# Two conv-attention blocks with GroupNorm, depthwise convolutions and linear attention

A Trainium2 kernel in raw Bass, and a series of changes to it. Each change is traced through the code, then its result is given.

The kernel runs two attention blocks over sixteen 16-by-16 images taken as eight pairs, with one hand-written instruction stream per engine. TensorE does transposes, projections and the banded convolution products in eight PSUM banks; ScalarE evacuates banks and applies scales, exponentials and tanh; VectorE does statistics, softmax terms, masks and transposes; GPSIMD builds the convolution bands in the four slots of `tband`. The second phase is a loop of steps on TensorE, ScalarE and VectorE in which the end of block 0 overlaps the start of block 1, followed by a 48-group convolution whose operands are split into high and low parts. Ordering between engines is by counting semaphores: a producer raises a count on completion, and consumers wait for a count derived from the pair or group index. Ring slots, PSUM banks and some SBUF bytes serve several purposes in turn, so the waits also guard reuse.

## The inputs

The reference program's inputs, by name, type and shape:

~~~text
x: float32 [16, 128, 16, 16]
L0_conv_g_norm: float32 [128]
L0_conv_q_w1: float32 [128, 128]
L0_conv_q_dw: float32 [128, 1, 3, 3]
L0_conv_k_w1: float32 [128, 128]
L0_conv_k_dw: float32 [128, 1, 3, 3]
L0_conv_v_w1: float32 [128, 128]
L0_conv_v_dw: float32 [128, 1, 3, 3]
L0_conv_out_w: float32 [128, 128]
L0_conv_g_out: float32 [128]
L1_conv_w_qkv: float32 [384, 128]
L1_conv_w_dw: float32 [384, 1, 5, 5]
L1_conv_w_pw: float32 [384, 8, 1, 1]
L1_conv_w_proj: float32 [128, 256]
L1_conv_bn_gamma: float32 [128]
L1_conv_bn_beta: float32 [128]
L1_conv_bn_mean: float32 [128]
L1_conv_bn_var: float32 [128]
~~~

## The kernel

This version passes the check below. Parts that the changes do not touch are left out, as marked.

~~~python
from contextlib import ExitStack
import concourse.bass as bass
from concourse import mybir
F32 = mybir.dt.float32
F32R = mybir.dt.float32r
I32 = mybir.dt.int32
ALU = mybir.AluOpType
ACT = mybir.ActivationFunctionType
AX = mybir.AxisListType
P = 128
C = 128
B, HH, WW = 16, 16, 16
NPOS = HH * WW
PAIRS = B // 2
PC = 2 * NPOS
XL, XH = 4, 4
CG = 8
NG = 3 * C // CG
GT = C // CG
HD0 = 16
HD1 = 8
NH1 = C // HD1
K0, K1 = 3, 5
PITCH0 = WW + K0 // 2
PITCH1 = WW + K1 // 2
PAD = 16
FRONT1 = 11
EARLY = 2
GN1 = ((0, 2, 8), (2, 5, 11), (5, 8, 14))
TSLOTS = 4
EPS = 1e-5
ATT_EPS = 1e-15
RSQRT_MAGIC = 1597463007.0
NEWTON = 3
def conv_blocks_kernel(nc, x, g_norm, q_w1, q_dw, k_w1, k_dw, v_w1, v_dw, out_w, g_out,
                       w_qkv, w_dw, w_pw, w_proj, bn_gamma, bn_beta, bn_mean, bn_var, out):
    ctx = ExitStack()
    with ctx:
        def sb(name, shape, dt=F32):
            return ctx.enter_context(nc.sbuf_tensor(name, shape, dt))
        def sem(name):
            return ctx.enter_context(nc.semaphore(name))
# ... lines 43 to 91 left out
        dwst0 = cflat[0:CG, W0 + 13 * C:W0 + 13 * C + NG * K0 * K0]
        dwst1 = cflat[0:CG, W0 + 17 * C:W0 + 17 * C + NG * K1 * K1]
        with nc.sbuf_tensor("rings", [P, 5, 2, PC], F32) as rings:
            ring_a, ring_b, ring_c, ring_d, ring_e = (rings[:, n] for n in range(5))
        band_parts = sb("band_parts", [P, TSLOTS, 2, K1 * C], F32R)
        with nc.sbuf_tensor("taps0", [P, NG * K0 * PITCH0], F32) as taps0:
            pass
        cin_parts = sb("cin_parts", [P, TSLOTS, 2, B * HH], F32R)
        bank = [ctx.enter_context(nc.psum_tensor(f"bank{n}", [P, 512], F32)) for n in range(8)]
        gn_sums = bank[0], bank[4], bank[7]
        s_x = [sem(f"x_quarter{n}_loaded") for n in range(4)]
        s_w0 = sem("block0_weights_loaded")
        s_w = sem("other_weights_loaded")
        s_dw = sem("taps_loaded")
        s_zero = sem("tap_rows_zeroed")
        s_z0 = sem("tap_rows0_ready")
        s_z1 = sem("tap_rows1_ready")
        s_t0 = sem("taps0_shifted")
        s_t1 = sem("taps1_shifted")
# ... lines 111 to 170 left out
        block = ctx.enter_context(nc.Block())
        def tile(t, xl):
            return t[:, xl * P:(xl + 1) * P]
        def image(t, b):
            return t.rearrange("p (n y b) -> p n y b", b=2, y=HH)[:, :, :, b]
        def image3(t, b):
            return t.rearrange("p (l h y b) -> p l h y b", l=XL, h=XH, b=2)[:, :, :, :, b]
        def natural(t):
            return t.rearrange("p (y h l) -> p l h y", h=XH, l=XL)
        def head_q(h):
            return cpos[:, 0, :, :, h * HD0:(h + 1) * HD0].rearrange("p i x d -> p (i x) d")
# ... lines 182 to 199 left out
        def _(pool):
            g = nc.gpsimd
            links = [0]
            def link(ins):
                links[0] += 1
                ins.then_inc(s_pool, 1)
                pool.wait_ge(s_pool, links[0])
# ... lines 207 to 210 left out
            def block_diagonal(m, w):
                mw = m[:, :].rearrange("p (n w) -> p n w", w=w)
                link(g.affine_select(out=mw, in_=mw, compare_op=ALU.is_ge, fill=0.0, base=0,
                                     pattern=[[-w, P // w], [0, w]], channel_multiplier=1))
                return g.affine_select(out=mw, in_=mw, compare_op=ALU.is_ge, fill=0.0, base=w - 1,
                                       pattern=[[w, P // w], [0, w]], channel_multiplier=-1)
# ... lines 217 to 245 left out
            with pool.Fori(0, NG // TSLOTS) as it:
                for j in range(TSLOTS):
                    pool.wait_ge(s_grp, it * TSLOTS + (j + 1))
                    src = d0[:, bass.ds(it * TSLOTS + j, 1), :, 0:WW].rearrange("p g k n -> p (g k) n")
                    g.tensor_tensor(out=tband[:, j, 0:K0 * C].rearrange("p (k x o) -> p k x o", k=K0, o=CG),
                                    in0=src.unsqueeze(3).broadcast_to([P, K0, WW, CG]),
                                    in1=mask_c[:, :].unsqueeze(1).unsqueeze(1).broadcast_to([P, K0, WW, CG]),
                                    op=ALU.mult).then_inc(s_tb, 1)
            def mask_v(i, ready):
                for b in range(2):
                    last = g.tensor_scalar(ring_v[:, i % 2, b, :, 0:C], cpos[:, 2, i], mask_b[:, b:b + 1], 1.0,
                                           ALU.mult, ALU.mult)
                last.then_inc(ready, 1)
# ... lines 259 to 266 left out
            pool.wait_ge(s_t1, 16 * WW)
            pool.wait_ge(s_wte, 2)
            d1 = taps1[:, :].rearrange("p (h t k n) -> p h t k n", t=3, k=K1, n=PITCH1)
            pwv = pw[:, :, :].rearrange("p (h t) o -> p h t o", t=3)
            for t in range(3):
                with pool.Fori(0, GT // TSLOTS) as it:
                    for j in range(TSLOTS):
                        pool.wait_ge(s_lo, it * TSLOTS + (t * GT + j + 1))
                        src = d1[:, bass.ds(it * TSLOTS + j, 1), t, :, 0:WW].rearrange("p h k n -> p (h k) n")
                        w = pwv[:, bass.ds(it * TSLOTS + j, 1), t, :]
                        g.tensor_tensor(out=tband[:, j, :].rearrange("p (k x o) -> p k x o", k=K1, o=CG),
                                        in0=src.unsqueeze(3).broadcast_to([P, K1, WW, CG]),
                                        in1=w.unsqueeze(1).broadcast_to([P, K1, WW, CG]),
                                        op=ALU.mult).then_inc(s_tb, 1)
            pool.wait_ge(s_ce, 2 + NG)
            for i in range(PAIRS):
                pool.wait_ge(s_kv, PAIRS + i - 1)
                mask_v(i, s_v1)
        @block.scalar
        def _(act):
# ... lines 287 to 306 left out
            a.activation(w0t[:, :], bank[0][:, 0:3 * C], ACT.Copy, scale=vecs[:, 0:1])
            a.mul(owt[:, :], bank[0][:, 3 * C:4 * C], 0.5).then_inc(s_wte, 1)
            def normed(n, src, dst):
                act.wait_ge(s_ln, n + 1)
                for xl in range(XL):
                    last = a.activation(tile(dst, xl), tile(src, xl), ACT.Identity,
                                        scale=ln_s[:, n % 2, xl:xl + 1], bias=ln_b[:, n % 2, xl:xl + 1])
                last.then_inc(s_nrm, 1)
            def xg(i):
                if i >= 2:
                    act.wait_ge(s_xgt, i - 1)
                for b in range(2):
                    n = 2 * i + b
                    last = a.activation(image3(ring_a[:, i % 2, :], b), natural(xin[:, n * NPOS:(n + 1) * NPOS]),
                                        ACT.Identity, scale=gn_s[:, n:n + 1], bias=gn_b[:, n:n + 1])
                last.then_inc(s_xg, 1)
            def front_normed(i):
                if i >= 2:
                    act.wait_ge(s_nrm_t, i - 1)
                normed(i, bank[i % 2][:, :], ring_b[:, i % 2, :])
            def xn(i):
                act.wait_ge(s_nrm_t, i + 1)
                if i >= 2:
                    act.wait_ge(s_qkv, 3 * (i - 1))
                a.copy(ring_c[:, i % 2, :], bank[2 + i % 2][:, :]).then_inc(s_xn, 1)
            act.wait_ge(s_gn, 1)
            xg(0)
            for step in range(PAIRS + 2):
                if step + 1 < PAIRS:
                    if step + 1 == PAIRS // 2:
                        act.wait_ge(s_gn, 2)
                    xg(step + 1)
                if 0 <= step - 2 < PAIRS:
                    xn(step - 2)
                if 0 <= step - 1 < PAIRS:
                    front_normed(step - 1)
            act.wait_ge(s_wt, 2)
            a.copy(w1t[:, :], bank[4][:, 0:3 * C])
            a.copy(pw[:, :, :].rearrange("p g c -> p (g c)"), bank[2][:, 0:3 * C])
            a.copy(wpt[:, :, :].rearrange("p t c -> p (t c)"), bank[3][:, 0:2 * C]).then_inc(s_wte, 1)
            for h in range(C // HD0):
                for b in range(2):
                    last = a.copy(image3(xres[:, h, :], b), natural(xin[:, (2 * h + b) * NPOS:(2 * h + b + 1) * NPOS]))
                last.then_inc(s_xp, 1)
                act.wait_ge(s_qs, h + 1)
                a.activation(head_q(h), head_q(h), ACT.Exp).then_inc(s_qe, 1)
            def k_exp(i):
                act.wait_ge(s_kn, i + 1)
                if i >= 2:
                    act.wait_ge(s_kt, i - 1)
                for b in range(2):
                    n = 2 * i + b
                    last = a.activation(image(ring_a[:, i % 2, :], b), image(bank[0][:, :], b), ACT.Exp,
                                        bias=kneg[:, n:n + 1], accum_out=ksum[:, n:n + 1])
                last.then_inc(s_ke, 1)
            def q_out(i):
                if i >= 2:
                    act.wait_ge(s_o, i - 1)
                a.copy(ring_b[:, i % 2, :], bank[1][:, :]).then_inc(s_qc, 1)
            def k_out(i):
                act.wait_ge(s_kt, i + 1)
                if i >= 2:
                    act.wait_ge(s_cx, i - 1)
                a.copy(ring_c[:, i % 2, :], bank[2][:, :]).then_inc(s_kp, 1)
            def tanh(i):
                act.wait_ge(s_o, i + 1)
                if i >= 2:
                    act.wait_ge(s_pr, i - 1)
                a.activation(ring_d[:, i % 2, :], bank[4][:, :], ACT.Tanh, scale=0.5).then_inc(s_th, 1)
            def z_normed(i):
                if i >= 2:
                    act.wait_ge(s_zt, i - 1)
                normed(PAIRS + i, bank[5 + i % 2][:, :], ring_e[:, i % 2, :])
            def xg1(i):
                act.wait_ge(s_gn, 3 + [i < i1 for i0, i1, _ in GN1].index(True))
                act.wait_ge(s_kt, PAIRS) if i < 2 else act.wait_ge(s_qkv, 3 * PAIRS + 3 * (i - 1))
                for b in range(2):
                    n = 2 * i + b
                    last = a.activation(image(ring_a[:, i % 2, :], b), image(xres[:, i, :], b),
                                        ACT.Identity, scale=gn_s[:, n:n + 1], bias=gn_b[:, n:n + 1])
                last.then_inc(s_xg1, 1)
            def front1(i):
                act.wait_ge(s_cin, 3 * PAIRS + 3 * i + 1)
                act.wait_ge(s_o, PAIRS) if i < 2 else act.wait_ge(s_qt1, i - 1)
                a.activation(ring_b[:, i % 2, :], bank[0][:, :], ACT.Relu).then_inc(s_q1, 1)
                act.wait_ge(s_cin, 3 * PAIRS + 3 * i + 2)
                act.wait_ge(s_cx, PAIRS) if i < 2 else act.wait_ge(s_kv, i - 1)
                a.activation(ring_c[:, i % 2, :], bank[1][:, :], ACT.Relu).then_inc(s_k1, 1)
                act.wait_ge(s_cin, 3 * PAIRS + 3 * i + 3)
                for b in range(2):
                    last = a.activation(ring_v[:, i % 2, b, :, 0:C],
                                        bank[2][:, :].rearrange("p (x c) -> p x c", x=XL),
                                        ACT.Copy, scale=mask_b[:, b:b + 1])
                last.then_inc(s_v1, 1)
            def q_out1(n):
                act.wait_ge(s_qt1, n + 1)
                act.wait_ge(s_pr, PAIRS) if n < 2 else act.wait_ge(s_num, n - 1)
                a.activation(ring_d[:, n % 2, :].rearrange("p (b n y) -> p b n y", b=2, y=HH),
                             bank[3][:, :].rearrange("p (n y b) -> p b n y", b=2, y=HH),
                             ACT.Copy if n < PAIRS else ACT.Relu).then_inc(s_qc1, 1)
            def half_out(i):
                act.wait_ge(s_ot, i + 1)
                a.copy(half0[:, i, :], bank[7][:, :]).then_inc(s_half, 1)
            def high_parts(g):
                if g < TSLOTS:
                    act.wait_ge((s_qt1, s_kv, s_num, s_ot)[g], PAIRS)
                else:
                    act.wait_ge(s_grp, NG + g + 1)
                act.wait_ge(s_cin, 6 * PAIRS)
                a.copy(cin_parts[:, g % TSLOTS, 0, :], cin[:, g, :])
                act.wait_ge(s_tb, NG + g + 1)
                a.copy(band_parts[:, g % TSLOTS, 0, :], tband[:, g % TSLOTS, :]).then_inc(s_hi, 1)
            for step in range(FRONT1 + PAIRS + 4):
                if 0 <= step - 3 < PAIRS:
                    tanh(step - 3)
                if 0 <= step - 1 < PAIRS:
                    q_out(step - 1)
                if 0 <= step - 5 < PAIRS:
                    z_normed(step - 5)
                if 0 <= step - 1 < PAIRS:
                    k_out(step - 1)
                if step < PAIRS:
                    k_exp(step)
                n = step - FRONT1
                if 0 <= n - 1 < PAIRS:
                    q_out1(n - 1)
                if 0 <= n - 4 < PAIRS:
                    half_out(n - 4)
                if 0 <= n < PAIRS:
                    front1(n)
                if 0 <= n + 1 < PAIRS:
                    xg1(n + 1)
                if 0 <= n - PAIRS - 1 < EARLY:
                    high_parts(n - PAIRS - 1)
            for g in range(EARLY, NG):
                high_parts(g)
            def k_relu(i):
                act.wait_ge(s_kv, PAIRS + i - 1)
                a.activation(ring_c[:, i % 2, :], cpos[:, 1, i].rearrange("p x c -> p (x c)"),
                             ACT.Relu).then_inc(s_k1, 1)
            def half1_out(i):
                act.wait_ge(s_ot, PAIRS + i + 1)
                if i >= 2:
                    act.wait_ge(s_fin, i - 1)
                a.copy(ring_a[:, i % 2, :], bank[7][:, :]).then_inc(s_half, 1)
            def y_out(i):
                act.wait_ge(s_y, i + 1)
                if i >= 2:
                    act.wait_ge(s_out[i % 2], 16 * (i // 2))
                for b in range(2):
                    last = a.copy(natural(ring_b[:, i % 2, b * NPOS:(b + 1) * NPOS]), image3(xres[:, i, :], b))
                last.then_inc(s_yp, 1)
# ... lines 459 to 468 left out
        def _(dve):
            v = nc.vector
            links = [0]
            def link(ins, meanwhile=None):
                links[0] += 1
                n = links[0]
                ins.then_inc(s_chain, 1)
                if meanwhile:
                    meanwhile.pop(0)()
                dve.wait_ge(s_chain, n)
            def rsqrt(dst, var, n, work=None):
                w, y, t = newt[:, 0, 0:n], newt[:, 1, 0:n], newt[:, 2, 0:n]
                link(v.tensor_scalar(w, var, EPS, None, ALU.add), work)
                link(v.tensor_scalar(y.bitcast(I32), w.bitcast(I32), -0.5, RSQRT_MAGIC, ALU.mult, ALU.add), work)
                for k in range(NEWTON):
                    link(v.tensor_tensor(t, y, y, ALU.mult), work)
                    link(v.scalar_tensor_tensor(out=t, in0=t, scalar=-0.5, in1=w, op0=ALU.mult, op1=ALU.mult), work)
                    link(v.scalar_tensor_tensor(out=y if k < NEWTON - 1 else dst, in0=t, scalar=1.5, in1=y,
                                                op0=ALU.add, op1=ALU.mult), work)
            def tap_rows():
                dve.wait_ge(s_dw, 16 * 4)
                for n, (zrow, st, ks, pitch, ready) in enumerate(((zrow0, dwst0, K0, PITCH0, s_z0),
                                                                  (zrow1, dwst1, K1, PITCH1, s_z1))):
                    dve.wait_ge(s_zero, n + 1)
                    rows = zrow[:, PAD:PAD + NG * ks * pitch].rearrange("c (r n) -> c r n", n=pitch)
                    v.tensor_copy(rows[:, :, 0:ks],
                                  st.rearrange("c (r k) -> c r k", k=ks)[:, :, ::-1]).then_inc(ready, 1)
            def small_masks():
                v.tensor_reduce(mask_c[:, :], ident[:, :].rearrange("p (j o) -> p o j", o=CG), op=ALU.add, axis=AX.X)
                link(v.tensor_reduce(mask_b[:, :], ident[:, :].rearrange("p (h y b) -> p b h y", h=XH, b=2),
                                     op=ALU.add, axis=AX.XY))
                for s in range(2):
                    for xl in range(XL):
                        last = v.tensor_copy(ring_v[:, s, :, xl, C], mask_b[:, :])
                last.then_inc(s_mask, 1)
            def fold_batchnorm():
                dve.wait_ge(s_w, 16 * 8)
                for t in range(3):
                    v.tensor_copy(pwrep[:, t], pwst[:, t, :].unsqueeze(1).broadcast_to([P, WW, CG]))
                rsqrt(bn_inv[:, :], vecs[:, 5:6], 1)
                link(v.tensor_tensor(bn_bias[:, :], bn_inv[:, :], vecs[:, 2:3], ALU.mult))
                v.tensor_scalar(wproj, wproj, bn_bias[:, :], None, ALU.mult).then_inc(s_bnw, 1)
                link(v.tensor_tensor(bn_inv[:, :], bn_bias[:, :], vecs[:, 4:5], ALU.mult))
                v.tensor_tensor(bn_bias[:, :], vecs[:, 3:4], bn_inv[:, :], ALU.subtract)
            def gn_aggregate(c, b0, n):
                for b in range(b0, b0 + n):
                    last = v.bn_aggr(gmv[:, b, :], gstats[:, b, :])
                last.then_inc(s_gnv, 1)
            def gn_variance(c, b0, n, ps):
                m, d = gtmp[:, 0, 0:n], gtmp[:, 1, 0:n]
                dve.wait_ge(s_gnp, 2 * c + 1)
                dve.wait_ge(s_gnv, 2 * c + 1)
                link(v.tensor_copy(m, ps[:, 0:n]))
                link(v.tensor_tensor(d, gmv[:, b0:b0 + n, 0], m, ALU.subtract))
                link(v.tensor_tensor(d, d, d, ALU.mult))
                v.tensor_tensor(gmv[:, b0:b0 + n, 1], gmv[:, b0:b0 + n, 1], d, ALU.add).then_inc(s_gnv, 1)
            def gn_scale(c, b0, n, ps, work=None):
                dve.wait_ge(s_gnp, 2 * c + 2)
                link(v.tensor_copy(gtmp[:, 2, 0:n], ps[:, B:B + n]))
                rsqrt(gn_s[:, b0:b0 + n], gtmp[:, 2, 0:n], n, work)
                v.scalar_tensor_tensor(out=gn_b[:, b0:b0 + n], in0=gtmp[:, 0, 0:n], scalar=-1.0,
                                       in1=gn_s[:, b0:b0 + n], op0=ALU.mult, op1=ALU.mult).then_inc(s_gn, 1)
            def tile_stats(n, src, xl):
                if xl == 0:
                    if n >= 1:
                        dve.wait_ge(s_lmv, n)
                    dve.wait_ge(s_xgt, n + 1) if n < PAIRS else dve.wait_ge(s_pr, n - PAIRS + 1)
                return v.bn_stats(lstats[:, xl, :], tile(src, xl))
            def moments(n, src, work, begun=0):
                for xl in range(begun, XL):
                    last = tile_stats(n, src, xl)
                link(last, work)
                if n >= 2:
                    dve.wait_ge(s_ln, n - 1)
                for xl in range(XL):
                    last = v.bn_aggr(lmv[:, n % 2, xl, :], lstats[:, xl, :])
                last.then_inc(s_lmv, 1)
            def conv_in(t, i, ps):
                v.transpose(cin[:, t * GT:(t + 1) * GT, 32 * i:32 * i + 32],
                            ps[:, :].rearrange("p (x g c) -> p g x c", x=XL, c=CG)).then_inc(s_cin, 1)
            def x_stats(b0, b1):
                for b in range(b0, b1):
                    if b % 4 == 0:
                        dve.wait_ge(s_x[b // 4], 16)
                    last = v.bn_stats(gstats[:, b, :], xin[:, b * NPOS:(b + 1) * NPOS])
                return last
# ... lines 555 to 559 left out
            for step in range(PAIRS + 3):
                work = []
                if 0 <= step - 3 < PAIRS:
                    def unit(t, i=step - 3):
                        u = 3 * i + t
                        dve.wait_ge(s_qkv, u + 1)
                        conv_in(t, i, bank[4 + u % 4])
                    work = [lambda t=t: unit(t) for t in range(3)]
                if step < PAIRS:
                    moments(step, bank[step % 2][:, :], work)
                for left in work:
                    left()
                if step == 0:
                    link(x_stats(3 * B // 4, B))
                    gn_aggregate(1, B // 2, B // 2)
                if step == 1:
                    gn_variance(1, B // 2, B // 2, bank[7])
                if step == 2:
                    gn_scale(1, B // 2, B // 2, bank[7])
# ... lines 579 to 585 left out
            def conv_out(n):
                dve.wait_ge(s_grp, TSLOTS + 2 * (n + 1))
                for j in range(2):
                    t, g = divmod((2 * n + j) % NG, GT)
                    last = v.transpose(cpos[:, t, :, :, g * CG:(g + 1) * CG],
                                       bank[n % 2][:, j * B * HH:(j + 1) * B * HH])
                last.then_inc(s_ce, 1)
            def over_head(t):
                return t[:, :].unsqueeze(2).broadcast_to([P, PAIRS * XL, HD0])
            def q_shift(h):
                dve.wait_ge(s_ce, 2 + h + 1)
                if h:
                    dve.wait_ge(s_qs, h)
                link(v.tensor_reduce(qmax[:, :], head_q(h), op=ALU.max, axis=AX.X))
                v.tensor_tensor(head_q(h), head_q(h), over_head(qmax), ALU.subtract).then_inc(s_qs, 1)
            def q_scale(h):
                dve.wait_ge(s_qe, h + 1)
                if h:
                    dve.wait_ge(s_qn, h)
                link(v.tensor_reduce(qsum[:, :], head_q(h), op=ALU.add, axis=AX.X))
                link(v.reciprocal(qsum[:, :], qsum[:, :]))
                v.tensor_tensor(head_q(h), head_q(h), over_head(qsum), ALU.mult).then_inc(s_qn, 1)
# ... lines 608 to 616 left out
            def k_max(i):
                dve.wait_ge(s_kq, i + 1)
                v.tensor_reduce(kneg[:, 2 * i:2 * i + 2],
                                bank[0][:, :].rearrange("p (n y b) -> p b n y", b=2, y=HH),
                                op=ALU.max, axis=AX.XY, negate=True).then_inc(s_kn, 1)
            def ctx_mask(i):
                dve.wait_ge(s_ke, i + 1)
                link(v.reciprocal(krec[:, 2 * i:2 * i + 2], ksum[:, 2 * i:2 * i + 2]))
                dve.wait_ge(s_cx, i + 1)
                if i >= 2:
                    dve.wait_ge(s_o, i - 1)
                for b in range(2):
                    last = v.scalar_tensor_tensor(
                        out=ctxm[:, i % 2, b, 0:C], in0=bank[3][:, b * C:(b + 1) * C],
                        scalar=krec[:, 2 * i + b:2 * i + b + 1], in1=mask16[:, :], op0=ALU.mult, op1=ALU.mult)
                last.then_inc(s_cm, 1)
            def silu(i):
                dve.wait_ge(s_th, i + 1)
                v.scalar_tensor_tensor(out=ring_d[:, i % 2, :], in0=ring_d[:, i % 2, :], scalar=1.0,
                                       in1=bank[4][:, :], op0=ALU.add, op1=ALU.mult).then_inc(s_sl, 1)
            def x1(i):
                dve.wait_ge(s_zt, i + 1)
                dve.wait_ge(s_xp, i + 1)
                v.scalar_tensor_tensor(out=xres[:, i, :], in0=bank[7][:, :], scalar=vecs[:, 1:2],
                                       in1=xres[:, i, :], op0=ALU.mult, op1=ALU.add).then_inc(s_x1, 1)
            def x1_stats(i):
                dve.wait_ge(s_x1, i + 1)
                for b in range(2):
                    last = v.bn_stats(gstats[:, 2 * i + b, :], image(xres[:, i, :], b))
                for c, (i0, i1, _) in enumerate(GN1):
                    if i == i1 - 1:
                        link(last)
                        gn_aggregate(2 + c, 2 * i0, 2 * (i1 - i0))
            def kv_mask(n):
                dve.wait_ge(s_kv, n + 1)
                dve.wait_ge(s_o, PAIRS) if n < 2 else dve.wait_ge(s_num, n - 1)
                for b in range(2):
                    o = b * (C + 1)
                    v.tensor_tensor(ctxm[:, n % 2, b, 0:C], bank[4][:, o:o + C], mask8[:, :], ALU.mult)
                    last = v.tensor_scalar(ctxm[:, n % 2, b, C:C + NH1],
                                           mask8[:, :].rearrange("p (h d) -> p h d", d=HD1)[:, :, 0],
                                           bank[4][:, o + C:o + C + 1], None, ALU.mult)
                last.then_inc(s_kvm, 1)
            def attn_div(n):
                dve.wait_ge(s_num, n + 1)
                dve.wait_ge(s_zt, PAIRS) if n < 2 else dve.wait_ge(s_ot, n - 1)
                s = n % 2
                tiles = [bank[5 + b][:, 0:2 * (C + NH1)].rearrange("p (j c) -> p j c", j=2) for b in range(2)]
                for b in range(2):
                    last = v.tensor_scalar(den[:, s, b, :, :], tiles[b][:, :, C:C + NH1], ATT_EPS, None, ALU.add)
                link(last)
                dv = den[:, s, :, :, :].rearrange("p b j h -> p (b j h)")
                link(v.reciprocal(dv, dv))
                for b in range(2):
                    last = v.tensor_tensor(
                        ring_e[:, s, 2 * b * C:2 * (b + 1) * C].rearrange("p (j h d) -> p j h d", j=2, d=HD1),
                        tiles[b][:, :, 0:C].rearrange("p j (h d) -> p j h d", d=HD1),
                        den[:, s, b, :, :].unsqueeze(3).broadcast_to([P, 2, NH1, HD1]), ALU.mult)
                last.then_inc(s_div, 1)
            dve.sem_inc(s_lo, TSLOTS)
            for step in range(FRONT1 + PAIRS + 3):
                work = []
                n = step - FRONT1
                if 0 <= step - 6 < PAIRS:
                    work.append(lambda: x1(step - 6))
                begun = 0
                for c, (i0, i1, at) in enumerate(GN1):
                    if step == at + 1 + (c == 0):
                        if 0 <= step - 4 < PAIRS:
                            begun = XL - 1
                            work[0:0] = [lambda xl=xl: tile_stats(PAIRS + step - 4, bank[5 + step % 2][:, :], xl)
                                         for xl in range(begun)]
                        gn_scale(2 + c, 2 * i0, 2 * (i1 - i0), gn_sums[c], work)
                if 0 <= step - 4 < PAIRS:
                    moments(PAIRS + step - 4, bank[5 + step % 2][:, :], work, begun)
                for left in work:
                    left()
                if 0 <= step - 3 < PAIRS:
                    silu(step - 3)
                if 0 <= step - 2 < PAIRS:
                    ctx_mask(step - 2)
                if 0 <= step - 6 < PAIRS:
                    x1_stats(step - 6)
                if step < PAIRS:
                    k_max(step)
                if 0 <= n - 3 < PAIRS:
                    attn_div(n - 3)
                if 0 <= n - 2 < PAIRS:
                    kv_mask(n - 2)
                for c, (i0, i1, at) in enumerate(GN1):
                    if step == at:
                        gn_variance(2 + c, 2 * i0, 2 * (i1 - i0), gn_sums[c])
                if 0 <= n < PAIRS:
                    for t in range(3):
                        dve.wait_ge(s_qkv, 3 * PAIRS + 3 * n + t + 1)
                        conv_in(t, n, bank[t])
            def low_parts(g):
                if g >= TSLOTS:
                    dve.wait_ge(s_grp, NG + g + 1)
                dve.wait_ge(s_hi, g + 1)
                for part, whole in ((cin_parts, cin[:, g, :]), (band_parts, tband[:, g % TSLOTS, :])):
                    last = v.tensor_tensor(part[:, g % TSLOTS, 1, :], whole,
                                           part[:, g % TSLOTS, 0, :].bitcast(F32), ALU.subtract)
                last.then_inc(s_lo, 1)
            for g in range(3):
                low_parts(g)
            for n in range(NG // 2, NG):
                for g in (2 * (n - NG // 2) + 3, 2 * (n - NG // 2) + 4):
                    if g < NG:
                        low_parts(g)
                conv_out(n)
            def y(i):
                dve.wait_ge(s_fin, i + 1)
                for b in range(2):
                    r = image(xres[:, i, :], b)
                    last = v.scalar_tensor_tensor(
                        out=r, in0=bank[2][:, b * NPOS:(b + 1) * NPOS].rearrange("p (n y) -> p n y", y=HH),
                        scalar=bn_bias[:, :], in1=r, op0=ALU.add, op1=ALU.add)
                last.then_inc(s_y, 1)
# ... lines 736 to 743 left out
        def _(pe):
            t_ = nc.tensor
            def transposes(dst, src):
                for xl in range(XL):
                    last = t_.transpose(tile(dst, xl), src(xl), ident[:, :])
                return last
            def product(dst, stationary, moving, start=True, stop=True):
                return t_.matmul(dst, stationary, moving, start=start, stop=stop, skip_group_check=True)
            def gn_mean(c, k, b0, n, ps):
                pe.wait_ge(s_gnv, 2 * c + k + 1)
                product(ps[:, B * k:B * k + n], mean4[:, :], gmv[:, b0:b0 + n, k]).then_inc(s_gnp, 1)
            pe.wait_ge(s_const, 1)
            for k in range(2):
# ... lines 757 to 761 left out
            last.then_inc(s_wt, 1)
            pe.wait_ge(s_wte, 1)
            for step in range(PAIRS + 3):
                if step < PAIRS:
                    i = step
                    pe.wait_ge(s_xg, i + 1)
                    if i >= 2:
                        pe.wait_ge(s_nrm, i - 1)
                    transposes(bank[i % 2], lambda xl: tile(ring_a[:, i % 2, :], xl)).then_inc(s_xgt, 1)
                if 0 <= step - 2 < PAIRS:
                    i = step - 2
                    pe.wait_ge(s_nrm, i + 1)
                    if i >= 2:
                        pe.wait_ge(s_xn, i - 1)
                    transposes(bank[2 + i % 2], lambda xl: tile(ring_b[:, i % 2, :], xl)).then_inc(s_nrm_t, 1)
                if 0 <= step - 3 < PAIRS:
                    i = step - 3
                    pe.wait_ge(s_xn, i + 1)
                    for t in range(3):
                        u = 3 * i + t
                        if u >= 4:
                            pe.wait_ge(s_cin, u - 3)
                        if u == 3:
                            pe.wait_ge(s_gn, 2)
                        for xl in range(XL):
                            last = product(tile(bank[4 + u % 4], xl), tile(ring_c[:, i % 2, :], xl),
# ... lines 788 to 795 left out
            pe.wait_ge(s_w, 16 * 8)
            pe.wait_ge(s_cin, 3 * PAIRS)
            for n in range(3):
                t_.transpose(tile(bank[4], n), wst[4 + n], ident[:, :])
# ... lines 800 to 824 left out
            def conv_in_parts():
                order = [K1 // 2] + [k for k in range(K1) if k != K1 // 2]
                with pe.Fori(0, NG // TSLOTS) as it:
                    for j in range(TSLOTS):
# ... lines 829 to 831 left out
                        for q_band, q_in in ((0, 0), (0, 1), (1, 0)):
                            if (q_band, q_in) == (0, 0):
                                pe.wait_ge(s_hi, it * TSLOTS + (j + 1))
                            elif q_in:
                                pe.wait_ge(s_lo, it * TSLOTS + (TSLOTS + j + 1))
                            src = cin_parts[:, j, q_in, :].rearrange("p (i n) -> p i n", i=PAIRS)
                            for k in order:
                                dy = k - K1 // 2
                                lo, hi = max(0, -dy), min(HH, HH - dy)
                                last = product(dst[:, :, 2 * lo:2 * hi],
# ... lines 842 to 844 left out
                                               stop=q_band == 1 and k == order[-1])
                        last.then_inc(s_grp, 1)
            def kq_transpose(i):
                if i == 0:
                    pe.wait_ge(s_ce, 2 + NG // 2)
                    pe.wait_ge(s_qn, C // HD0)
                else:
                    pe.wait_ge(s_ke, i)
                    pe.wait_ge(s_qc, i)
                transposes(bank[0], lambda xl: cpos[:, 1, i, xl])
                transposes(bank[1], lambda xl: cpos[:, 0, i, xl]).then_inc(s_kq, 1)
            def k_back(i):
                pe.wait_ge(s_ke, i + 1)
                if i >= 1:
                    pe.wait_ge(s_kp, i)
                transposes(bank[2], lambda xl: tile(ring_a[:, i % 2, :], xl)).then_inc(s_kt, 1)
            def context(i):
                pe.wait_ge(s_kp, i + 1)
                pe.wait_ge(s_vm, i + 1)
                if i >= 1:
                    pe.wait_ge(s_cm, i)
                for xl in range(XL):
                    last = product(bank[3][:, 0:2 * C], tile(ring_c[:, i % 2, :], xl), ring_v[:, i % 2, :, xl, 0:C],
                                   start=xl == 0, stop=xl == XL - 1)
                last.then_inc(s_cx, 1)
            def attend(i):
                pe.wait_ge(s_cm, i + 1)
                pe.wait_ge(s_qc, i + 1)
                if i >= 1:
                    pe.wait_ge(s_sl, i)
                for b in range(2):
                    last = product(image(bank[4][:, :], b), ctxm[:, i % 2, b, 0:C], image(ring_b[:, i % 2, :], b))
                last.then_inc(s_o, 1)
            def project(i):
                pe.wait_ge(s_sl, i + 1)
                if i >= 2:
                    pe.wait_ge(s_nrm, PAIRS + i - 1)
                for xl in range(XL):
                    last = product(tile(bank[5 + i % 2], xl), tile(ring_d[:, i % 2, :], xl), owt[:, :])
                last.then_inc(s_pr, 1)
            def z_transpose(i):
                pe.wait_ge(s_nrm, PAIRS + i + 1)
                if i >= 1:
                    pe.wait_ge(s_x1, i)
                transposes(bank[7], lambda xl: tile(ring_e[:, i % 2, :], xl)).then_inc(s_zt, 1)
            pe.wait_ge(s_wte, 2)
            def qkv1(i):
                pe.wait_ge(s_xg1, i + 1)
                w = w1t[:, :].rearrange("p (h t e) -> p t h e", t=3, e=HD1)
                for t, (free, free0) in enumerate(((s_q1, s_qc), (s_k1, s_kp), (s_v1, s_kp))):
                    if i == 0:
                        pe.wait_ge(s_ke, PAIRS)
                        pe.wait_ge(free0, PAIRS)
                    else:
                        pe.wait_ge(free, i)
                    for xl in range(XL):
                        last = product(tile(bank[t], xl), tile(ring_a[:, i % 2, :], xl), w[:, t])
                    last.then_inc(s_qkv, 1)
            def q_transpose1(n, src):
                if n == 0:
                    pe.wait_ge(s_cm, PAIRS)
                else:
                    pe.wait_ge(s_qc1, n)
                transposes(bank[3], src).then_inc(s_qt1, 1)
            def kv_product(n):
                pe.wait_ge(s_k1, n + 1)
                pe.wait_ge(s_v1, n + 1)
                if n == 0:
                    pe.wait_ge(s_gn, 4)
                else:
                    pe.wait_ge(s_kvm, n)
                for xl in range(XL):
                    last = product(bank[4][:, 0:2 * (C + 1)], tile(ring_c[:, n % 2, :], xl), ring_v[:, n % 2, :, xl, :],
                                   start=xl == 0, stop=xl == XL - 1)
                last.then_inc(s_kv, 1)
            def attend1(n):
                pe.wait_ge(s_kvm, n + 1)
                pe.wait_ge(s_qc1, n + 1)
                if n == 0:
                    pe.wait_ge(s_nrm, 2 * PAIRS)
                else:
                    pe.wait_ge(s_div, n)
                for b in range(2):
                    for j in range(2):
                        last = product(bank[5 + b][:, j * (C + NH1):(j + 1) * (C + NH1)],
                                       tile(ring_d[:, n % 2, :], 2 * b + j), ctxm[:, n % 2, b, :])
                last.then_inc(s_num, 1)
            def o_transpose(n):
                pe.wait_ge(s_div, n + 1)
                if n == 0:
                    pe.wait_ge(s_gn, 5)
                else:
                    pe.wait_ge(s_half, n)
                transposes(bank[7], lambda xl: tile(ring_e[:, n % 2, :], xl)).then_inc(s_ot, 1)
            for step in range(FRONT1 + PAIRS + 4):
                n = step - FRONT1
                for c, (i0, i1, at) in enumerate(GN1):
                    if c and step == at + 1:
                        gn_mean(2 + c, 1, 2 * i0, 2 * (i1 - i0), gn_sums[c])
                if 0 <= step - 6 < PAIRS:
                    z_transpose(step - 6)
                if 0 <= step - 4 < PAIRS:
                    project(step - 4)
                if 0 <= step - 3 < PAIRS:
                    attend(step - 3)
                if 0 <= step - 2 < PAIRS:
                    context(step - 2)
                if 0 <= step - 1 < PAIRS:
                    k_back(step - 1)
                if step < PAIRS:
                    kq_transpose(step)
                for c, (i0, i1, at) in enumerate(GN1):
                    if step == at:
                        pe.wait_ge((s_ke, s_sl, s_x1)[c], PAIRS)
                        gn_mean(2 + c, 0, 2 * i0, 2 * (i1 - i0), gn_sums[c])
                if 0 <= n - 3 < PAIRS:
                    attend1(n - 3)
                if 0 <= n - 2 < PAIRS:
                    kv_product(n - 2)
                if 0 <= n - 1 < PAIRS:
                    pe.wait_ge(s_q1, n)
                    q_transpose1(n - 1, lambda xl: tile(ring_b[:, (n - 1) % 2, :], xl))
                if step == GN1[0][2] + 1:
                    gn_mean(2, 1, 0, 2 * GN1[0][1], gn_sums[0])
                if 0 <= n - 4 < PAIRS:
                    o_transpose(n - 4)
                if 0 <= n < PAIRS:
                    qkv1(n)
            pe.wait_ge(s_v1, PAIRS)
            conv_in_parts()
            def final(i):
                pe.wait_ge(s_half, PAIRS + i + 1)
                if i >= 1:
                    pe.wait_ge(s_y, i)
                product(bank[2][:, :], wpt[:, 0, :], half0[:, i, :], stop=False)
                product(bank[2][:, :], wpt[:, 1, :], ring_a[:, i % 2, :], start=False).then_inc(s_fin, 1)
            pe.wait_ge(s_ce, 2 + NG)
            for step in range(PAIRS + 3):
# ... lines 983 to 991 left out
_INS = ["x", "L0_conv_g_norm", "L0_conv_q_w1", "L0_conv_q_dw", "L0_conv_k_w1", "L0_conv_k_dw", "L0_conv_v_w1",
        "L0_conv_v_dw", "L0_conv_out_w", "L0_conv_g_out", "L1_conv_w_qkv", "L1_conv_w_dw", "L1_conv_w_pw",
        "L1_conv_w_proj", "L1_conv_bn_gamma", "L1_conv_bn_beta", "L1_conv_bn_mean", "L1_conv_bn_var"]
def kernel(**inputs):
# ... lines 996 to 1001 left out
    for name in _INS:
        a = _np.ascontiguousarray(inputs[name])
        arrays[f"in_{name}_dram"] = a
        args.append(nc.dram_tensor(f"in_{name}_dram", a.shape, _mybir.dt.from_np(a.dtype), kind="ExternalInput").ap())
    shape = inputs["x"].shape
    args.append(nc.dram_tensor("out_dram", shape, _mybir.dt.float32, kind="ExternalOutput").ap())
# ... lines 1008 to 1011 left out
~~~

## The check

Each version is built for the chip and then run in the instruction-level simulator with its race detector on. The run must end, and the outputs must be finite and agree with the reference within bounds. A version can fail by a data race (a PSUM bank conflict among them), a semaphore race, a deadlock, NaN or inf, wrong values, a read of memory that it has not written, or a refusal by the build. The simulator fills memory that was never written with NaN and refuses most reads of bytes that still belong to an earlier tile.

## Change 1, to the kernel above

~~~diff
--- before.py
+++ after.py
@@ -566,6 +566,7 @@
                         conv_in(t, i, bank[4 + u % 4])
                     work = [lambda t=t: unit(t) for t in range(3)]
                 if step < PAIRS:
+                    dve.wait_ge(s_xgt, step + 1)
                     moments(step, bank[step % 2][:, :], work)
                 for left in work:
                     left()
@@ -673,22 +674,17 @@
                         tiles[b][:, :, 0:C].rearrange("p j (h d) -> p j h d", d=HD1),
                         den[:, s, b, :, :].unsqueeze(3).broadcast_to([P, 2, NH1, HD1]), ALU.mult)
                 last.then_inc(s_div, 1)
-            dve.sem_inc(s_lo, TSLOTS)
             for step in range(FRONT1 + PAIRS + 3):
                 work = []
                 n = step - FRONT1
                 if 0 <= step - 6 < PAIRS:
                     work.append(lambda: x1(step - 6))
-                begun = 0
                 for c, (i0, i1, at) in enumerate(GN1):
-                    if step == at + 1 + (c == 0):
-                        if 0 <= step - 4 < PAIRS:
-                            begun = XL - 1
-                            work[0:0] = [lambda xl=xl: tile_stats(PAIRS + step - 4, bank[5 + step % 2][:, :], xl)
-                                         for xl in range(begun)]
-                        gn_scale(2 + c, 2 * i0, 2 * (i1 - i0), gn_sums[c], work)
+                    if step == at + 1:
+                        gn_scale(2 + c, 2 * i0, 2 * (i1 - i0), gn_sums[c])
                 if 0 <= step - 4 < PAIRS:
-                    moments(PAIRS + step - 4, bank[5 + step % 2][:, :], work, begun)
+                    dve.wait_ge(s_pr, step - 4 + 1)
+                    moments(PAIRS + step - 4, bank[5 + step % 2][:, :], work)
                 for left in work:
                     left()
                 if 0 <= step - 3 < PAIRS:
@@ -718,6 +714,7 @@
                     last = v.tensor_tensor(part[:, g % TSLOTS, 1, :], whole,
                                            part[:, g % TSLOTS, 0, :].bitcast(F32), ALU.subtract)
                 last.then_inc(s_lo, 1)
+            dve.sem_inc(s_lo, TSLOTS)
             for g in range(3):
                 low_parts(g)
             for n in range(NG // 2, NG):
~~~

This change moves the `s_lo` pre-increment to just before `low_parts`, runs the first `gn_scale` of the second phase a step earlier without interleaved work, and adds waits on `s_xgt` and `s_pr`. Two things are to be checked: whether VectorE can reach `dve.sem_inc(s_lo, TSLOTS)` while ScalarE waits on `s_tb` in `high_parts`, and whether `gn_mean(2, 1, ...)` can issue before that earlier `gn_scale` finishes.

After its first loop GPSIMD has raised `s_tb` `NG` = 48 times. In step 20 ScalarE's `act.wait_ge(s_tb, NG + g + 1)` asks for 49, and GPSIMD's next band waits for `s_lo` at 1. VectorE's loop ends in step 21 with `attn_div(7)`, which needs `s_num` at 8 and `s_ot` at 6. `attend1(7)` needs `q_out1(7)`, and `o_transpose(5)` needs `half_out(4)`; ScalarE ran both in step 19. VectorE therefore reaches `dve.sem_inc(s_lo, TSLOTS)` while ScalarE waits, and four bands follow.

`gn_scale(2, ...)` heads VectorE's step 9 and waits for `s_gnp` at 6, raised by `gn_mean(2, 1, ...)` late in TensorE's step 9. Ahead of it TensorE needs `s_x1` at 3, `s_sl` at 6, `s_cm` at 7 and `s_gnv` at 6. These come from `x1(2)`, `silu(5)`, `ctx_mask(6)` and `gn_variance`, all in VectorE's step 8. Nothing reaches into step 9, so no circle closes. `qkv1(0)` reuses `bank[0]` only after `xg1(0)`, which waits for `s_gn` at 3. The added `s_xgt` and `s_pr` waits repeat counts that `tile_stats` requires.

Verdict: it passes the check.

Result: the version passed the check.

## Change 2, on top of change 1

~~~diff
--- before.py
+++ after.py
@@ -25,7 +25,6 @@
 PITCH1 = WW + K1 // 2
 PAD = 16
 FRONT1 = 11
-EARLY = 2
 GN1 = ((0, 2, 8), (2, 5, 11), (5, 8, 14))
 TSLOTS = 4
 EPS = 1e-5
@@ -342,8 +341,8 @@
                     front_normed(step - 1)
             act.wait_ge(s_wt, 2)
             a.copy(w1t[:, :], bank[4][:, 0:3 * C])
-            a.copy(pw[:, :, :].rearrange("p g c -> p (g c)"), bank[2][:, 0:3 * C])
-            a.copy(wpt[:, :, :].rearrange("p t c -> p (t c)"), bank[3][:, 0:2 * C]).then_inc(s_wte, 1)
+            a.copy(pw[:, :, :].rearrange("p g c -> p (g c)"), bank[0][:, 0:3 * C])
+            a.copy(wpt[:, :, :].rearrange("p t c -> p (t c)"), bank[1][:, 0:2 * C]).then_inc(s_wte, 1)
             for h in range(C // HD0):
                 for b in range(2):
                     last = a.copy(image3(xres[:, h, :], b), natural(xin[:, (2 * h + b) * NPOS:(2 * h + b + 1) * NPOS]))
@@ -436,10 +435,14 @@
                     front1(n)
                 if 0 <= n + 1 < PAIRS:
                     xg1(n + 1)
-                if 0 <= n - PAIRS - 1 < EARLY:
-                    high_parts(n - PAIRS - 1)
-            for g in range(EARLY, NG):
-                high_parts(g)
+            act.wait_ge(s_num, PAIRS)
+            act.wait_ge(s_ot, PAIRS)
+            for g in range(NG):
+                if g >= TSLOTS:
+                    act.wait_ge(s_grp, NG + g + 1)
+                a.copy(cin_parts[:, g % TSLOTS, 0, :], cin[:, g, :])
+                act.wait_ge(s_tb, NG + g + 1)
+                a.copy(band_parts[:, g % TSLOTS, 0, :], tband[:, g % TSLOTS, :]).then_inc(s_hi, 1)
             def k_relu(i):
                 act.wait_ge(s_kv, PAIRS + i - 1)
                 a.activation(ring_c[:, i % 2, :], cpos[:, 1, i].rearrange("p x c -> p (x c)"),
@@ -522,21 +525,17 @@
                 link(v.tensor_tensor(d, gmv[:, b0:b0 + n, 0], m, ALU.subtract))
                 link(v.tensor_tensor(d, d, d, ALU.mult))
                 v.tensor_tensor(gmv[:, b0:b0 + n, 1], gmv[:, b0:b0 + n, 1], d, ALU.add).then_inc(s_gnv, 1)
-            def gn_scale(c, b0, n, ps, work=None):
+            def gn_scale(c, b0, n, ps):
                 dve.wait_ge(s_gnp, 2 * c + 2)
                 link(v.tensor_copy(gtmp[:, 2, 0:n], ps[:, B:B + n]))
-                rsqrt(gn_s[:, b0:b0 + n], gtmp[:, 2, 0:n], n, work)
+                rsqrt(gn_s[:, b0:b0 + n], gtmp[:, 2, 0:n], n)
                 v.scalar_tensor_tensor(out=gn_b[:, b0:b0 + n], in0=gtmp[:, 0, 0:n], scalar=-1.0,
                                        in1=gn_s[:, b0:b0 + n], op0=ALU.mult, op1=ALU.mult).then_inc(s_gn, 1)
-            def tile_stats(n, src, xl):
-                if xl == 0:
-                    if n >= 1:
-                        dve.wait_ge(s_lmv, n)
-                    dve.wait_ge(s_xgt, n + 1) if n < PAIRS else dve.wait_ge(s_pr, n - PAIRS + 1)
-                return v.bn_stats(lstats[:, xl, :], tile(src, xl))
-            def moments(n, src, work, begun=0):
-                for xl in range(begun, XL):
-                    last = tile_stats(n, src, xl)
+            def moments(n, src, work):
+                if n >= 1:
+                    dve.wait_ge(s_lmv, n)
+                for xl in range(XL):
+                    last = v.bn_stats(lstats[:, xl, :], tile(src, xl))
                 link(last, work)
                 if n >= 2:
                     dve.wait_ge(s_ln, n - 1)
@@ -936,7 +935,7 @@
             for step in range(FRONT1 + PAIRS + 4):
                 n = step - FRONT1
                 for c, (i0, i1, at) in enumerate(GN1):
-                    if c and step == at + 1:
+                    if step == at + 1:
                         gn_mean(2 + c, 1, 2 * i0, 2 * (i1 - i0), gn_sums[c])
                 if 0 <= step - 6 < PAIRS:
                     z_transpose(step - 6)
@@ -961,8 +960,6 @@
                 if 0 <= n - 1 < PAIRS:
                     pe.wait_ge(s_q1, n)
                     q_transpose1(n - 1, lambda xl: tile(ring_b[:, (n - 1) % 2, :], xl))
-                if step == GN1[0][2] + 1:
-                    gn_mean(2, 1, 0, 2 * GN1[0][1], gn_sums[0])
                 if 0 <= n - 4 < PAIRS:
                     o_transpose(n - 4)
                 if 0 <= n < PAIRS:
~~~

This change reads `pw` and `wpt` from `bank[0]` and `bank[1]`, replaces `high_parts` with one loop behind waits on `s_num` and `s_ot`, and simplifies `moments`, `gn_scale` and the `gn_mean` placement. Two things are to be checked: whether the new waits cover every earlier access to the bytes of `cin_parts`, and whether TensorE's transposed weights lie in the two banks now read.

On ScalarE's own queue `front1(7)` has waited for `s_cin` at 24 + 21 + 3 = 48, so `cin` is complete. `cin_parts` is allocated after `taps0` closes; the readers of `taps0` are GPSIMD's 48 products, whose bands the first block's convolution consumed before `attend1(7)` raised `s_num` to 8. For `g >= TSLOTS` the wait on `s_grp` frees the slot. This place holds.

The copies of `bank[0][:, 0:3 * C]` and `bank[1][:, 0:2 * C]` stand behind `act.wait_ge(s_wt, 2)`, TensorE's count for weight transposes. The diff moves no transpose, and the version it starts from finds these weights in `bank[2]` and `bank[3]`. Banks 0 and 1 hold the first block's convolution: `conv_out(n)` reads `bank[n % 2]` after `s_grp`.

TensorE goes on from its transposes to those groups, while ScalarE waits on no `s_grp` ahead of these copies; TensorE's printed `pe.wait_ge(s_wte, 2)` stands only ahead of the step loop that calls `qkv1`. A group's write and the `pw` copy therefore meet unordered in `bank[0]`. The Trainium skill's page "PSUM — Partial Sum Buffer" says the hardware does not arbitrate this.

Verdict: it fails with a data race.

Result: the version failed with a data race.

~~~text
PsumBankConflict: PSUM bank conflict (core 0): Activation READ(bank0) and the earlier PE WRITE(bank0) both use PSUM bank 0, partitions 0-31, and nothing orders them: the earlier instruction is PE instruction #179 and engine Activation is only synchronized with PE instructions through #176. Two engines may not access one 2048-byte PSUM bank within the same 32-partition quadrant at the same time, reads included and whether or not their bytes overlap (here partitions 0-127 on PE and 0-127 on Activation): the bank is one single-ported RAM per partition and the hardware does not arbitrate. On trn2 the NEFF runs to completion and NRT reports TRAINIUM_NC_ERROR_TYPE_PSUM_COLLISION (NRT_EXEC_COMPLETED_WITH_ERR, code 1004), a colliding read can return corrupted data and a colliding Activation or DVE write is mostly dropped; measured for every pairing of a PE write, an Activation read or write and a DVE read or write in one block, clean across quadrants and across banks. Order the two with a semaphore wait, or put them on different banks. (neuron-cc's scheduler fences such pairs, in a pass concourse does not run; Tile serializes the accesses to each PSUM bank.)
[cut]
~~~

## Change 3, on top of change 1

~~~diff
--- before.py
+++ after.py
@@ -25,7 +25,6 @@
 PITCH1 = WW + K1 // 2
 PAD = 16
 FRONT1 = 11
-EARLY = 2
 GN1 = ((0, 2, 8), (2, 5, 11), (5, 8, 14))
 TSLOTS = 4
 EPS = 1e-5
@@ -332,12 +331,12 @@
             act.wait_ge(s_gn, 1)
             xg(0)
             for step in range(PAIRS + 2):
+                if 0 <= step - 2 < PAIRS:
+                    xn(step - 2)
                 if step + 1 < PAIRS:
                     if step + 1 == PAIRS // 2:
                         act.wait_ge(s_gn, 2)
                     xg(step + 1)
-                if 0 <= step - 2 < PAIRS:
-                    xn(step - 2)
                 if 0 <= step - 1 < PAIRS:
                     front_normed(step - 1)
             act.wait_ge(s_wt, 2)
@@ -407,15 +406,6 @@
             def half_out(i):
                 act.wait_ge(s_ot, i + 1)
                 a.copy(half0[:, i, :], bank[7][:, :]).then_inc(s_half, 1)
-            def high_parts(g):
-                if g < TSLOTS:
-                    act.wait_ge((s_qt1, s_kv, s_num, s_ot)[g], PAIRS)
-                else:
-                    act.wait_ge(s_grp, NG + g + 1)
-                act.wait_ge(s_cin, 6 * PAIRS)
-                a.copy(cin_parts[:, g % TSLOTS, 0, :], cin[:, g, :])
-                act.wait_ge(s_tb, NG + g + 1)
-                a.copy(band_parts[:, g % TSLOTS, 0, :], tband[:, g % TSLOTS, :]).then_inc(s_hi, 1)
             for step in range(FRONT1 + PAIRS + 4):
                 if 0 <= step - 3 < PAIRS:
                     tanh(step - 3)
@@ -436,10 +426,14 @@
                     front1(n)
                 if 0 <= n + 1 < PAIRS:
                     xg1(n + 1)
-                if 0 <= n - PAIRS - 1 < EARLY:
-                    high_parts(n - PAIRS - 1)
-            for g in range(EARLY, NG):
-                high_parts(g)
+            act.wait_ge(s_num, PAIRS)
+            act.wait_ge(s_ot, PAIRS)
+            for g in range(NG):
+                if g >= TSLOTS:
+                    act.wait_ge(s_grp, NG + g + 1)
+                a.copy(cin_parts[:, g % TSLOTS, 0, :], cin[:, g, :])
+                act.wait_ge(s_tb, NG + g + 1)
+                a.copy(band_parts[:, g % TSLOTS, 0, :], tband[:, g % TSLOTS, :]).then_inc(s_hi, 1)
             def k_relu(i):
                 act.wait_ge(s_kv, PAIRS + i - 1)
                 a.activation(ring_c[:, i % 2, :], cpos[:, 1, i].rearrange("p x c -> p (x c)"),
@@ -522,21 +516,17 @@
                 link(v.tensor_tensor(d, gmv[:, b0:b0 + n, 0], m, ALU.subtract))
                 link(v.tensor_tensor(d, d, d, ALU.mult))
                 v.tensor_tensor(gmv[:, b0:b0 + n, 1], gmv[:, b0:b0 + n, 1], d, ALU.add).then_inc(s_gnv, 1)
-            def gn_scale(c, b0, n, ps, work=None):
+            def gn_scale(c, b0, n, ps):
                 dve.wait_ge(s_gnp, 2 * c + 2)
                 link(v.tensor_copy(gtmp[:, 2, 0:n], ps[:, B:B + n]))
-                rsqrt(gn_s[:, b0:b0 + n], gtmp[:, 2, 0:n], n, work)
+                rsqrt(gn_s[:, b0:b0 + n], gtmp[:, 2, 0:n], n)
                 v.scalar_tensor_tensor(out=gn_b[:, b0:b0 + n], in0=gtmp[:, 0, 0:n], scalar=-1.0,
                                        in1=gn_s[:, b0:b0 + n], op0=ALU.mult, op1=ALU.mult).then_inc(s_gn, 1)
-            def tile_stats(n, src, xl):
-                if xl == 0:
-                    if n >= 1:
-                        dve.wait_ge(s_lmv, n)
-                    dve.wait_ge(s_xgt, n + 1) if n < PAIRS else dve.wait_ge(s_pr, n - PAIRS + 1)
-                return v.bn_stats(lstats[:, xl, :], tile(src, xl))
-            def moments(n, src, work, begun=0):
-                for xl in range(begun, XL):
-                    last = tile_stats(n, src, xl)
+            def moments(n, src, work):
+                if n >= 1:
+                    dve.wait_ge(s_lmv, n)
+                for xl in range(XL):
+                    last = v.bn_stats(lstats[:, xl, :], tile(src, xl))
                 link(last, work)
                 if n >= 2:
                     dve.wait_ge(s_ln, n - 1)
@@ -900,6 +890,7 @@
             def q_transpose1(n, src):
                 if n == 0:
                     pe.wait_ge(s_cm, PAIRS)
+                    pe.wait_ge(s_gn, 3)
                 else:
                     pe.wait_ge(s_qc1, n)
                 transposes(bank[3], src).then_inc(s_qt1, 1)
@@ -907,7 +898,7 @@
                 pe.wait_ge(s_k1, n + 1)
                 pe.wait_ge(s_v1, n + 1)
                 if n == 0:
-                    pe.wait_ge(s_gn, 4)
+                    pe.wait_ge(s_sl, PAIRS)
                 else:
                     pe.wait_ge(s_kvm, n)
                 for xl in range(XL):
@@ -936,7 +927,7 @@
             for step in range(FRONT1 + PAIRS + 4):
                 n = step - FRONT1
                 for c, (i0, i1, at) in enumerate(GN1):
-                    if c and step == at + 1:
+                    if step == at + 1:
                         gn_mean(2 + c, 1, 2 * i0, 2 * (i1 - i0), gn_sums[c])
                 if 0 <= step - 6 < PAIRS:
                     z_transpose(step - 6)
@@ -961,8 +952,6 @@
                 if 0 <= n - 1 < PAIRS:
                     pe.wait_ge(s_q1, n)
                     q_transpose1(n - 1, lambda xl: tile(ring_b[:, (n - 1) % 2, :], xl))
-                if step == GN1[0][2] + 1:
-                    gn_mean(2, 1, 0, 2 * GN1[0][1], gn_sums[0])
                 if 0 <= n - 4 < PAIRS:
                     o_transpose(n - 4)
                 if 0 <= n < PAIRS:
~~~

This change moves `xn` ahead of `xg`, inlines `high_parts` behind `s_num` and `s_ot`, simplifies the statistics helpers, and alters the first waits of `q_transpose1` and `kv_product`. Two things are to be checked: whether `gn_scale` has read its sums from `bank[4]` before `kv_product(0)` overwrites them, and whether the new waits order `cin` and the ring reads before `cin_parts` and `band_parts` are written.

`gn_scale(3, ...)` heads VectorE's step 12 and reads `bank[4]` in `link(v.tensor_copy(gtmp[:, 2, 0:n], ps[:, B:B + n]))`; `link` holds VectorE until that copy completes. `x1(6)` comes later in step 12 and raises `s_x1` to 7. In TensorE's step 13 `z_transpose(7)` waits for `s_x1` at 7 and stands ahead of `kv_product(0)`. The sums are read before the overwrite, and `s_sl` at 8 closes `silu`'s reads of that bank.

`front1(7)` on ScalarE's queue has waited for `s_cin` at 24 + 21 + 3 = 48, so `cin` is complete. `s_ot` reaches 8 with `o_transpose(7)` in step 22, behind `qkv1(7)`, `q_transpose1(7)`, `kv_product(7)` and `attend1(7)`. The Trainium skill's page "TensorE: Matmul & The Clock Gate" has matmuls complete in program order, so the ring reads are over before either parts buffer is written. From `g` = 4 on, `s_grp` at `NG + g + 1` frees each slot.

`xn(i)` needs TensorE's step `i + 2`, which needs `xg(i + 2)` and `front_normed(i)`, both in ScalarE's step `i + 1`; the new order closes no circle.

Verdict: it passes the check.

Result: the version passed the check.

## Change 4, on top of change 3

~~~diff
--- before.py
+++ after.py
@@ -97,7 +97,7 @@
             pass
         cin_parts = sb("cin_parts", [P, TSLOTS, 2, B * HH], F32R)
         bank = [ctx.enter_context(nc.psum_tensor(f"bank{n}", [P, 512], F32)) for n in range(8)]
-        gn_sums = bank[0], bank[4], bank[7]
+        gn_sums = bank[3][:, 3 * C:4 * C], bank[4][:, 3 * C:4 * C], bank[4][:, 3 * C:4 * C]
         s_x = [sem(f"x_quarter{n}_loaded") for n in range(4)]
         s_w0 = sem("block0_weights_loaded")
         s_w = sem("other_weights_loaded")
@@ -418,10 +418,10 @@
                 if step < PAIRS:
                     k_exp(step)
                 n = step - FRONT1
+                if 0 <= n - 4 < PAIRS:
+                    half_out(n - 4)
                 if 0 <= n - 1 < PAIRS:
                     q_out1(n - 1)
-                if 0 <= n - 4 < PAIRS:
-                    half_out(n - 4)
                 if 0 <= n < PAIRS:
                     front1(n)
                 if 0 <= n + 1 < PAIRS:
@@ -669,9 +669,6 @@
                 n = step - FRONT1
                 if 0 <= step - 6 < PAIRS:
                     work.append(lambda: x1(step - 6))
-                for c, (i0, i1, at) in enumerate(GN1):
-                    if step == at + 1:
-                        gn_scale(2 + c, 2 * i0, 2 * (i1 - i0), gn_sums[c])
                 if 0 <= step - 4 < PAIRS:
                     dve.wait_ge(s_pr, step - 4 + 1)
                     moments(PAIRS + step - 4, bank[5 + step % 2][:, :], work)
@@ -692,6 +689,8 @@
                 for c, (i0, i1, at) in enumerate(GN1):
                     if step == at:
                         gn_variance(2 + c, 2 * i0, 2 * (i1 - i0), gn_sums[c])
+                    if step == at + 1:
+                        gn_scale(2 + c, 2 * i0, 2 * (i1 - i0), gn_sums[c])
                 if 0 <= n < PAIRS:
                     for t in range(3):
                         dve.wait_ge(s_qkv, 3 * PAIRS + 3 * n + t + 1)
@@ -920,7 +919,7 @@
             def o_transpose(n):
                 pe.wait_ge(s_div, n + 1)
                 if n == 0:
-                    pe.wait_ge(s_gn, 5)
+                    pe.wait_ge(s_x1, PAIRS)
                 else:
                     pe.wait_ge(s_half, n)
                 transposes(bank[7], lambda xl: tile(ring_e[:, n % 2, :], xl)).then_inc(s_ot, 1)
@@ -943,8 +942,11 @@
                     kq_transpose(step)
                 for c, (i0, i1, at) in enumerate(GN1):
                     if step == at:
-                        pe.wait_ge((s_ke, s_sl, s_x1)[c], PAIRS)
+                        if c:
+                            pe.wait_ge(s_sl, PAIRS)
                         gn_mean(2 + c, 0, 2 * i0, 2 * (i1 - i0), gn_sums[c])
+                if 0 <= n - 4 < PAIRS:
+                    o_transpose(n - 4)
                 if 0 <= n - 3 < PAIRS:
                     attend1(n - 3)
                 if 0 <= n - 2 < PAIRS:
@@ -952,8 +954,6 @@
                 if 0 <= n - 1 < PAIRS:
                     pe.wait_ge(s_q1, n)
                     q_transpose1(n - 1, lambda xl: tile(ring_b[:, (n - 1) % 2, :], xl))
-                if 0 <= n - 4 < PAIRS:
-                    o_transpose(n - 4)
                 if 0 <= n < PAIRS:
                     qkv1(n)
             pe.wait_ge(s_v1, PAIRS)
~~~

This change moves `gn_sums` to the last columns of `bank[3]` and `bank[4]`, runs `gn_scale` later in its step, and moves `o_transpose` and `half_out` earlier. Two things are to be checked: whether `o_transpose(0)`, waiting on `s_x1`, finds `bank[7]` free without a circular wait, and whether the sums and the products sharing their banks stay intact until read.

`o_transpose(0)`, in TensorE's step 15, waits for `s_div` at 1 and `s_x1` at 8. `x1(7)` reads `bank[7]` and raises that eighth count in VectorE's step 13; `attn_div(0)` follows in step 14 after `attend1(0)` of TensorE's step 14. Neither needs step 15, and `gn_sums` no longer names `bank[7]`, so the bank is free and no circle closes.

In TensorE's step 8 `context(6)` writes `bank[3][:, 0:2 * C]` and raises `s_cx` to 7, which releases `ctx_mask(6)` to read it. After `k_back(7)`, `gn_mean(2, 0, ...)` writes columns 384 to 387 of that bank. With `c` = 0 its one wait is `s_gnv` at 5, raised by `x1_stats(1)` in VectorE's step 7, ahead of `ctx_mask(6)` in step 8. Read and write are unordered. Disjoint columns do not help: the Trainium skill's page "PSUM — Partial Sum Buffer" keeps engines apart per bank and quadrant.

A second fault lies later: `gn_scale(3, ...)` now follows `x1(6)` in step 12, so nothing orders its `bank[4]` read before `kv_product(0)` in step 13. Step 8 is met first.

Verdict: it fails with a data race.

Result: the version failed with a data race.

~~~text
PsumBankConflict: PSUM bank conflict (core 0): DVE READ(bank3) and the earlier PE WRITE(bank3) both use PSUM bank 3, partitions 0-31, and nothing orders them: the earlier instruction is PE instruction #489 and engine DVE is only synchronized with PE instructions through #484. Two engines may not access one 2048-byte PSUM bank within the same 32-partition quadrant at the same time, reads included and whether or not their bytes overlap (here partitions 0-127 on PE and 0-127 on DVE): the bank is one single-ported RAM per partition and the hardware does not arbitrate. On trn2 the NEFF runs to completion and NRT reports TRAINIUM_NC_ERROR_TYPE_PSUM_COLLISION (NRT_EXEC_COMPLETED_WITH_ERR, code 1004), a colliding read can return corrupted data and a colliding Activation or DVE write is mostly dropped; measured for every pairing of a PE write, an Activation read or write and a DVE read or write in one block, clean across quadrants and across banks. Order the two with a semaphore wait, or put them on different banks. (neuron-cc's scheduler fences such pairs, in a pass concourse does not run; Tile serializes the accesses to each PSUM bank.)
[cut]
~~~
